# A change to a kernel

A Trainium2 kernel in raw Bass. Each change is traced through the code before it is run; then its result is given, and at the end why.

## The inputs

From the reference program:

~~~python
kernel_name = 'mk_conv_seq_d1_conv_nhwc64_566d78'
_drawn_inputs = setup_inputs
def setup_inputs(seed: int = 0):
    np.random.seed(seed)
    _w = jnp.asarray
    def _rec_inputs():
        import jax
        import jax.numpy as jnp
        _gk = jax.random.key(seed)
        x = 7.22e-05 + 1 * jax.random.normal(jax.random.fold_in(_gk, 1), (8, 128, 128, 64), jnp.float32)
        return x
    x = _rec_inputs()
    def _L0_conv_setup():
        import jax, jax.numpy as jnp
        import numpy as np
        KR = 3
        def _neighborhood(x):
            B, H, W, C = x.shape
            xp = jnp.pad(x, ((0, 0), (1, 1), (1, 1), (0, 0)))
            views = [xp[:, 1 + i:1 + i + H, 1 + j:1 + j + W, :] for i in (-1, 0, 1) for j in (-1, 0, 1)]
            return jnp.stack(views, axis=3)
        def _conv(x, w, b):
            return jax.lax.conv_general_dilated(x, w, window_strides=(1, 1), padding='SAME', dimension_numbers=('NHWC', 'HWIO', 'NHWC')) + b
        key = jax.random.key(seed)
        ks = jax.random.split(key, 10)
        B, H, W, D = (8, 128, 128, 64)
        g = lambda k, shape, fan: jax.random.normal(k, shape, jnp.float32) * np.float32(1.0 / np.sqrt(fan))
        return {'x': jax.random.normal(ks[0], (B, H, W, D), jnp.float32), 'Q_P': g(ks[1], (D, D), D), 'K_P': g(ks[2], (D, D), D), 'V_P': g(ks[3], (D, D), D), 'ff1_kernel': g(ks[4], (3, 3, D, D), 9 * D), 'ff1_bias': jax.random.normal(ks[5], (D,), jnp.float32) * 0.01, 'ff2_kernel': g(ks[6], (3, 3, D, 2 * D), 9 * D), 'ff2_bias': jax.random.normal(ks[7], (2 * D,), jnp.float32) * 0.01, 'ff3_kernel': g(ks[8], (3, 3, 2 * D, D), 9 * 2 * D), 'ff3_bias': jax.random.normal(ks[9], (D,), jnp.float32) * 0.01}
    _L0_conv_all = _L0_conv_setup()
    _L0_conv_in = {k: v for k, v in _L0_conv_all.items() if k in ('Q_P', 'K_P', 'V_P', 'ff1_kernel', 'ff1_bias', 'ff2_kernel', 'ff2_bias', 'ff3_kernel', 'ff3_bias', )}
    del _L0_conv_all
    return {
        "x": x,
        "L0_conv_Q_P": _L0_conv_in["Q_P"],
        "L0_conv_K_P": _L0_conv_in["K_P"],
        "L0_conv_V_P": _L0_conv_in["V_P"],
        "L0_conv_ff1_kernel": _L0_conv_in["ff1_kernel"],
        "L0_conv_ff1_bias": _L0_conv_in["ff1_bias"],
        "L0_conv_ff2_kernel": _L0_conv_in["ff2_kernel"],
        "L0_conv_ff2_bias": _L0_conv_in["ff2_bias"],
        "L0_conv_ff3_kernel": _L0_conv_in["ff3_kernel"],
        "L0_conv_ff3_bias": _L0_conv_in["ff3_bias"],
    }
def setup_inputs(seed=0):
    import zlib
    import numpy as np
    out = dict(_drawn_inputs(seed))
    spreads = {}
    factors = {'L0_conv_ff1_bias': 21.716, 'L0_conv_ff2_bias': 8.0, 'L0_conv_ff3_bias': 8.0}
    for name, (base, spread) in spreads.items():
        noise = np.random.default_rng([zlib.crc32(name.encode()), seed]).standard_normal(out[name].shape)
        drawn = base * np.exp(spread * noise) if base else spread * noise
        out[name] = jnp.asarray(drawn.astype(out[name].dtype))
    for name, factor in factors.items():
        out[name] = (out[name] * factor).astype(out[name].dtype)
    return out
~~~

## The kernel

This version passes the check below. Parts that the changes do not touch are left out, as marked.

~~~python
from contextlib import ExitStack
import concourse.bass as bass
from concourse import mybir
import numpy as np
F32 = mybir.dt.float32
F32R = mybir.dt.float32r
BF16 = mybir.dt.bfloat16
ALU = mybir.AluOpType
ACT = mybir.ActivationFunctionType
AX_X = mybir.AxisListType.X
IMAGES, H, W, C = 8, 128, 128, 64
PAIRS = IMAGES // 2
BAND = 8
# ... lines 14 to 16 left out
PATCH = 8
HALO = PATCH + 2
KEYS = HALO * HALO
PATCHES = W // PATCH
GROUP = 4
GROUPS = PATCHES // GROUP
HALF = PATCHES // 2
WP = W + 2
WT = W // 2
RP = BAND // 2
# ... lines 27 to 32 stand in the diff
LOWER, UPPER = slice(0, C), slice(C, 128)
STREAMS = (2, 1, 0, 3)
PARTS = (slice(1, 3), slice(0, 4, 3))
# ... lines 36 to 42 left out
V, MIX, ASK = 1, 2, 3
# ... lines 44 to 53 left out
def build(nc, x_bands, x_keys, qt2, kt, vbd, w1, w2, w3, b1, b2, b3, window, eye, eye16, out):
    with ExitStack() as ctx:
# ... lines 56 to 59 left out
        def sem(name):
            return ctx.enter_context(nc.semaphore(name))
# ... lines 62 to 65 left out
        w1f = [sb(f"w1f{i}", [128, 4, 2, 128], F32) for i in range(2)]
        w2h = sb("w2h", [128, 4, 4, 128], F32R)
        w2l = sb("w2l", [128, 4, 4, 128], F32R)
        w3f = sb("w3f", [128, 4, 4, 128], F32)
# ... lines 70 to 76 left out
        xc = sb("xc", [128, HALO, WP], F32)
        xs = sb("xs", [128, BAND, W // 2], F32)
        xk = sb("xk", [KEYS, PATCHES, 128], F32)
# ... lines 80 to 82 left out
        expsum = sb("expsum", [128, GROUPS, GROUP], F32)
        expinv = sb("expinv", [128, GROUPS, GROUP], F32)
# ... lines 85 to 90 left out
        m2_sb = sb("m2_sb", [128, 2, RP, 2, WT], F32)
        size = RP * 2 * W
        work = sb("work", [128, 6 * size], F32)
        sums = [work[:, n * size:(n + 1) * size].rearrange("c (s i w) -> c s i w", s=RP, i=2) for n in range(4)]
        sums1 = work[:, 0:size].rearrange("c (n s i w) -> c n s i w", n=2, s=RP, i=2)
        du = work[:, 4 * size:6 * size].rearrange("c (s m i w) -> c s m i w", s=RP, m=4, i=2)
        dt = sb("dt", [128, RP + 1, 4, 2, WT], F32)
        duh = sb("duh", [128, RP + 1, 4, 2, WT], F32R)
# ... lines 99 to 104 stand in the diff
        for slots in (2, 2, 4, 4):
            n = slots * 3 * 128
            raws.append(work[:, at:at + n].rearrange("c (s t n) -> c s t n", s=slots, t=3))
            at += n
        half1 = work[:, at:at + 512].rearrange("c (i s n) -> c i s n", i=2, s=2)
        half2, half3 = (work[:, at + n:at + n + 512].rearrange("c (s n) -> c s n", s=4) for n in (512, 1024))
        w2_mid = dodd[:].rearrange("c s m i w -> c (s m i w)")[:, 0:1024].rearrange("c (m s n) -> c m s n", m=2, s=4)
# ... lines 112 to 118 stand in the diff
        const_in = sem("const_in")
        w1_in = sem("w1_in")
        w2_in = sem("w2_in")
        w3_in = sem("w3_in")
        w1_stage = [sem(f"w1{i}_stage") for i in range(2)]
        w2_stage = sem("w2_stage")
        w3_stage = sem("w3_stage")
        w_ready = sem("w_ready")
        zeroed = sem("zeroed")
        pool_zeroed = sem("pool_zeroed")
        qk_done = sem("qk_done")
        qk_ready = sem("qk_ready")
# ... lines 131 to 136 stand in the diff
        r_ready = sem("r_ready")
        scores_done = sem("scores_done")
        max_done = sem("max_done")
# ... lines 140 to 143 left out
        probt_ready = sem("probt_ready")
        mixed = sem("mixed")
        y_ready = sem("y_ready")
        t_ready = sem("t_ready")
        tile_done = sem("tile_done")
        half_done = sem("half_done")
        conv1_done = sem("conv1_done")
        phase_begun = sem("phase_begun")
# ... lines 152 to 154 left out
        relu_done = sem("relu_done")
# ... lines 156 to 184 left out
        def act_reads(G, which, behind=0):
            return G * ACT_READS + (which + 1 + ACT_READS - ACT_READS * behind - (1 if G is FINAL else 0))
        def middle_read(G, which, behind=0):
            n = {CONV1: 1, CONV3: 3, ODD: 5, EVEN: 6}[which]
            return G * DVE_READS + (n + DVE_READS - DVE_READS * behind - (2 if G is FINAL else 0))
        def outer_read(G, which, behind=0):
            n = {CONV1: 2, CONV3: 4, ODD: 7, EVEN: 8}[which]
            return G * DVE_READS + (n + DVE_READS - DVE_READS * behind - (2 if G is FINAL else 0))
        def relus(G, which, behind=0):
            return G * RELUS + ({CONV1: 1, ODD: 2, EVEN: 3}[which] - RELUS * behind)
        def parts(G, part, behind=0):
# ... lines 196 to 198 left out
        def split_weights(engine, wait, raw, wh, wl, mid, half, stage):
            g0, g1, g2 = (raw[:, :, t] for t in range(3))
            engine.tensor_tensor(half, g0, g2, ALU.add).then_inc(stage, 1)
            wait(stage, 1)
            engine.tensor_tensor(mid[:, 0], half, g1, ALU.add)
            engine.tensor_tensor(mid[:, 1], half, g1, ALU.subtract).then_inc(stage, 1)
            wait(stage, 2)
            engine.tensor_scalar(mid, mid, 0.5, None, ALU.mult)
            engine.tensor_scalar(g2, g2, -1.0, None, ALU.mult).then_inc(stage, 1)
            wait(stage, 3)
            streams = ((0, g0), (1, mid[:, 0]), (2, mid[:, 1]), (3, g2))
            for m, g in streams:
                last = engine.tensor_copy(wh[:, m], g)
            last.then_inc(stage, 1)
            wait(stage, 4)
            for m, g in streams:
                last = engine.tensor_tensor(wl[:, m], g, wh[:, m].bitcast(F32), ALU.subtract)
            return last
        def whole_weights(engine, wait, raw, wf, half, stage):
            g0, g1, g2 = (raw[:, :, t] for t in range(3))
            engine.tensor_tensor(half, g0, g2, ALU.add).then_inc(stage, 1)
            wait(stage, 1)
            engine.tensor_tensor(wf[:, 1], half, g1, ALU.add)
            engine.tensor_tensor(wf[:, 2], half, g1, ALU.subtract).then_inc(stage, 1)
            wait(stage, 2)
            engine.tensor_copy(wf[:, 0], g0)
            engine.tensor_scalar(wf[:, 3], g2, -1.0, None, ALU.mult)
            return engine.tensor_scalar(wf[:, 1:3], wf[:, 1:3], 0.5, None, ALU.mult)
        @block.sync
        def _(sp):
            for dst, src in ((qt_sb, qt2), (kt_sb, kt), (v_sb, vbd), (window_sb, window), (eye_sb, eye),
                             (eye16_sb, eye16)):
# ... lines 231 to 239 stand in the diff
                sp.dma_start(xk[:], x_keys[b]).then_inc(xk_in, 16)
            def load_xr(b):
                for i in range(2):
                    for odd, rows in ((i, LOWER), (1 - i, UPPER)):
                        sp.dma_start(xr[rows, :, i],
                                     x_bands[b][i * C:i * C + C, 1 + odd:1 + BAND:2, 1:1 + W]).then_inc(xr_in, 16)
            def keep(to, at, par, lo):
                for i, rows, image in ((0, FULL, FULL), (1, LOWER, UPPER), (1, UPPER, LOWER)):
                    sp.dma_start(kept[rows, to, at:at + 2, i],
                                 tf[image, par, lo:lo + 2, i, 1:1 + W]).then_inc(carried, 16)
            def keep_first(to, par):
                keep(to, 2, par, 0)
            def keep_last(to, par):
                keep(to, 0, par, 2)
            load_xc(0)
            load_xs(0)
# ... lines 256 to 277 stand in the diff
                sp.wait_ge(out_ready, G + 1)
                first = (G + p) * RP
                if k == 1:
                    to = slots[:, bass.ds(first - RP, 12)].rearrange("c (n s) i w -> c n s i w", s=6)[:, :, 0:2]
                    sp.dma_start(to, sums[CONV3].rearrange("c (n s) i w -> c n s i w", n=2)).then_inc(sent, 16)
                else:
                    sp.dma_start(slots[:, bass.ds(first, hi - lo)], sums[CONV3][:, lo:hi]).then_inc(sent, 16)
            def step(G, p, k, b, par, att):
                if att >= V:
                    sp.wait_ge(t_ready, b * 2 + 2)
                    load_xr(b + 1)
                if att >= ASK:
                    sp.wait_ge(scores_done, b * 8 + 24)
                    load_xs(b + 3)
                    load_xc(b + 3)
                sp.wait_ge(conv1_done, G * 8 + 8)
                sp.dma_start(dt[:, 0:1], dt[:, RP:RP + 1]).then_inc(t_kept, 16)
                if att >= MIX:
                    sp.wait_ge(mixed, b * 2 + 4)
                    load_xk(b + 2)
                sp.wait_ge(tile_done, filled(G, CONV3, 3))
                sp.dma_start(dodd[:, 0:2], dodd[:, RP:RP + 2]).then_inc(v_kept, 16)
                sp.dma_start(deven[:, 0:1], deven[:, RP:RP + 1]).then_inc(v_kept, 16)
                if p is not None:
                    store(G, p, k)
                else:
                    sp.wait_ge(out_ready, G + 1)
                if k != DRAIN:
                    keep_last(k % 2, k % 2)
                if att >= V:
                    keep_first(k % 2, par)
                sp.wait_ge(tile_done, filled(G, EVEN, 3))
                for t in (duh, dul):
                    sp.dma_start(t[:, 0:1].bitcast(F32), t[:, RP:RP + 1].bitcast(F32)).then_inc(u_kept, 16)
            schedule(sp, step)
            store(FINAL, PAIRS - 1, LAST)
            sp.wait_ge(sent, 16 * (FINAL + 2))
            sp.wait_ge(t_kept, 16 * (FINAL + 1))
            sp.wait_ge(u_kept, 32 * (FINAL + 1))
# ... lines 317 to 331 stand in the diff
                        to = (UPPER if rows is LOWER else LOWER) if swap else rows
                        bank = r_banks[to, n].rearrange("c (a r s) -> c a r s", r=PATCH, s=PATCH)
                        nc.tensor.matmul(bank, qk[rows],
                                         band[rows].rearrange("c r (a s) -> c a r s", s=PATCH),
                                         start=True, stop=True).then_inc(done, 1)
            banks = [[both[:, n, 0:GROUP * KEYS].rearrange("q (a n) -> q a n", n=KEYS) for n in range(2)]
                     for both in score_banks]
            def masks(half):
                mask = window_sb[:].rearrange("q (o n) -> q o n", o=1).broadcast_to([128, GROUP, KEYS])
                for n, swap in ((0, False), (1, True)):
# ... lines 342 to 348 stand in the diff
                        for rows in (LOWER, UPPER):
                            to = (UPPER if rows is LOWER else LOWER) if swap else rows
                            mm = nc.tensor.matmul(banks[half][n][to, a], rq[rows, patch],
                                                  xc[rows, :, patch * PATCH:patch * PATCH + HALO],
                                                  start=False, stop=a == GROUP - 1)
                            if a == GROUP - 1:
                                mm.then_inc(scores_done, 1)
            def turn(b, half):
                for a in range(HALF):
                    for n, rows in enumerate((LOWER, UPPER)):
                        last = nc.tensor.transpose(score_banks[half][0:KEYS, n, a * C:(a + 1) * C],
# ... lines 360 to 381 stand in the diff
                lo, hi = pairs1(k)
                if k == 0 and rows is not FULL:
                    lo = 1
                bank = conv_banks[:, i if m in (1, 2) else 2 + i]
                mm = nc.tensor.matmul(bank[(LOWER, UPPER)[o], n * 256 + lo * 64:n * 256 + hi * 64],
                                      w1f[i][rows, m, s, o * C:o * C + C], dt[rows, lo + s:hi + s, m, i],
# ... lines 388 to 390 left out
            def wholes(k, outer, first, ahead=None):
                for n, m in enumerate((0, 3) if outer else (2, 1)):
                    for i in range(2):
                        if ahead and n == i == 1:
                            ahead()
                        for o in ((0,) if k == DRAIN else (0, 1)):
                            tap1(k, i, m, n, FULL, o, o, first and n == 0, n == 1 and (k == DRAIN or not first))
            def quarters(k, outer, first):
                for n, m in enumerate((0, 3) if outer else (2, 1)):
                    for i, rows, o in ((0, LOWER, 0), (0, UPPER, 1), (1, UPPER, 0), (1, LOWER, 1)):
                        if o == 1 or k != DRAIN:
                            tap1(k, i, m, n, rows, o, 1 - o, n == 0 and (first or k == DRAIN), n == 1 and not first)
            def conv3_tile(G, k, j, ahead=None):
                if j == 0:
                    pe.wait_ge(dve_read, middle_read(RUN, EVEN) if G is FINAL else middle_read(G, CONV1))
# ... lines 406 to 409 left out
                bank = conv_banks[:, bank_of(CONV3, j)]
# ... lines 411 to 429 left out
                tap(1, 3, False, True).then_inc(tile_done, 1)
# ... lines 431 to 442 left out
            def begin2(G, k, j, b, att):
# ... lines 444 to 449 left out
                elif j == 2:
                    if att == ASK:
                        pe.wait_ge(probt_ready, b * 2 + 5)
                    elif att == MIX:
                        pe.wait_ge(y_ready, b * 2 + 4)
                    pe.wait_ge(du_high, G * 2 + 2)
                elif j == 3:
                    if att == ASK:
                        pe.wait_ge(probt_ready, b * 2 + 6)
                    elif att:
                        pe.wait_ge(t_ready, b * 2 + 2)
# ... lines 461 to 471 left out
            def end2(G, k, j, ahead=None):
# ... lines 473 to 478 left out
                odd.then_inc(tile_done, 1)
                even.then_inc(tile_done, 1)
            pe.wait_ge(const_in, 16 * 9)
            nc.tensor.matmul(near_banks[:, 0, 0:C], qt_sb[:], kt_sb[:], start=True, stop=True).then_inc(qk_done, 1)
# ... lines 483 to 518 stand in the diff
                    pe.wait_ge(dve_read, middle_read(G, EVEN))
                    if att:
                        pe.wait_ge(dt_done, b * 2 + 2)
                    else:
                        pe.wait_ge(t_kept, G * 16 + 32)
                    if att == ASK:
                        await_r(b + 3)
            def await_v(G, b, att):
                if att:
                    pe.wait_ge(dve_read, outer_read(G, EVEN, 1))
                    pe.wait_ge(y_ready, b * 2 + 2)
                if att == ASK:
                    pe.wait_ge(r_ready, b * 2 + 6)
            def await_turn(b):
                pe.wait_ge(y_ready, b * 2 + 4)
                pe.wait_ge(prob_ready, b * GROUPS + 3 * GROUPS)
            def values_and_scores(b, att):
                if att:
                    v_product(b)
                if att == ASK:
                    masks(0)
                    scores(b + 2, 0)
                    pe.wait_ge(t_ready, b * 2 + 2)
                    pe.sem_inc(phase_begun)
                    masks(1)
                    scores(b + 2, 1)
# ... lines 545 to 551 stand in the diff
                    wholes(k, True, True)
                    quarters(k, True, False)
                else:
                    quarters(k, False, True)
                    wholes(k, False, False, lambda: await_v(G, b, att))
                    if att:
                        v_product(b)
                    quarters(k, True, True)
                    if att == ASK:
                        masks(0)
                        scores(b + 2, 0)
                        pe.wait_ge(t_ready, b * 2 + 2)
                        pe.sem_inc(phase_begun)
# ... lines 565 to 579 stand in the diff
                begin2(G, k, 0, b, att)
                go_on2(G, k, 0)
                begin2(G, k, 1, b, att)
# ... lines 583 to 589 left out
                end2(G, k, 2)
                end2(G, k, 3, lambda: await_next(G, b, att))
            def pair(g0, last=False):
# ... lines 593 to 599 stand in the diff
            pair(RUN - BANDS, True)
            for n, att in enumerate((MIX, V, 0)):
                step(RUN - 3 + n, 2, RUN - 2 + n, att)
            step(RUN, DRAIN, RUN, 0)
            for j in range(4):
                conv3_tile(FINAL, LAST, j)
        @block.scalar
        def _(act):
            def exps(b, g):
                act.wait_ge(max_done, b * GROUPS + (g + 1))
                for a in range(GROUP):
                    last = nc.scalar.activation(prob[:, g, a], score_banks[g // 2][:, g % 2, a * KEYS:(a + 1) * KEYS],
# ... lines 612 to 621 stand in the diff
                               r_banks[:, half].rearrange("c (a n) -> c a n", n=C)).then_inc(r_ready, 1)
            def keep_turned(b, half):
                act.wait_ge(turned, b * 4 + (2 * half + 2))
                nc.scalar.copy(probt[:, half],
                               score_banks[half][0:KEYS].rearrange("n i (a q) -> n i a q", q=C)).then_inc(probt_ready, 1)
# ... lines 627 to 633 left out
            def keep_m2(G, k, which):
                lo, hi = pairs(which, k)
                act.wait_ge(tile_done, filled(G, which, 0))
                if which == CONV3:
                    act.wait_ge(dve_read, middle_read(RUN, EVEN) if G is FINAL else middle_read(G, EVEN, 1))
                else:
                    act.wait_ge(dve_read, middle_read(G, CONV1 if which == ODD else CONV3))
                bank = (conv_banks[:, 0] if which == CONV3 else conv2_bank(which, 0)).rearrange("c (s i w) -> c s i w",
                                                                                                i=2, w=WT)
                nc.scalar.copy(m2_sb[:, which % 2, lo:hi], bank[:, lo:hi]).then_inc(act_read, 1)
            def relu_conv1(G, k):
# ... lines 645 to 647 left out
                to = relued[CONV1]
# ... lines 649 to 654 left out
            def relu_conv2(G, k, which, behind=0):
# ... lines 656 to 658 left out
                to = relued[which]
                if k == DRAIN and which == EVEN:
                    nc.scalar.copy(to[:, 1, :, 1:1 + W], zeros[:, 0])
                nc.scalar.activation(to[:, lo:hi, :, 1:1 + W], sums[which][:, lo:hi], ACT.Relu,
                                     bias=bias[:, 1:2]).then_inc(relu_done, 1)
            def u_high(G, k, part):
                act.wait_ge(d_done[CONV1], parts(G, part))
                if part == 0:
                    act.wait_ge(u_kept, G * 32 + 32)
                streams, n = PARTS[part], new_slots(CONV1, k)
# ... lines 669 to 684 stand in the diff
                    keep_r(b + 2, 0)
                if p is not None:
                    relu_conv2(G, None, ODD, 1)
                if att == ASK:
                    keep_r(b + 2, 1)
# ... lines 690 to 695 stand in the diff
                if att == ASK:
                    exps(b + 2, 1)
                keep_m2(G, k, CONV3)
                if att == ASK:
                    exps(b + 2, 2)
                u_high(G, k, 0)
                if att == ASK:
# ... lines 703 to 718 left out
        def _(dve):
            def max_scores(b, g):
                dve.wait_ge(scores_done, b * 8 + (4 * (g // 2) + 4))
                nc.vector.tensor_reduce(negmax[:, g],
                                        score_banks[g // 2][:, g % 2, 0:GROUP * KEYS].rearrange("q (a n) -> q a n",
                                                                                                n=KEYS),
                                        AX_X, ALU.max, negate=True).then_inc(max_done, 1)
            def scale(b, g):
                dve.wait_ge(exp_done, b * GROUPS + (g + 1))
                nc.vector.reciprocal(expinv[:, g], expsum[:, g]).then_inc(inv_done, 1)
# ... lines 729 to 742 stand in the diff
                lo, hi = pairs3(k)
                dve.wait_ge(dve_read, outer_read(G, CONV3))
                dve.wait_ge(carried, carries(k, b))
# ... lines 746 to 748 left out
            def transform(to, src, slots, part, done):
                if part == 0:
                    x1, x2 = (src[:, 0:slots, :, c:c + W - 1:2] for c in (1, 2))
                    nc.vector.tensor_tensor(to[:, 0:slots, 2], x2, x1, ALU.subtract)
                    nc.vector.tensor_tensor(to[:, 0:slots, 1], x1, x2, ALU.add).then_inc(done, 1)
# ... lines 754 to 757 left out
            def t_inputs(G, b, par, part):
                if part == 0:
                    dve.wait_ge(t_ready, b * 2 + 2)
                    if G is not None:
                        dve.wait_ge(t_kept, G * 16 + 32)
                    else:
                        dve.wait_ge(pool_zeroed, 1)
# ... lines 765 to 770 left out
            def middle(G, k, which):
                lo, hi = pairs(which, k)
                bank = (conv_banks[:, 1] if which == CONV3 else conv2_bank(which, 1)).rearrange("c (s i w) -> c s i w",
# ... lines 774 to 777 left out
                dve.wait_ge(tile_done, filled(G, which, 1))
# ... lines 779 to 787 left out
            def middle1(G, k):
                lo, hi = pairs1(k)
                m1 = conv_banks[:, 0:2, 256 + lo * 64:256 + hi * 64].rearrange("c i (s w) -> c s i w", w=WT)
                m2 = m2_sb[:, 0, lo:hi]
                dve.wait_ge(act_read, act_reads(G, CONV1))
                dve.wait_ge(conv1_done, G * 8 + 4)
                nc.vector.tensor_tensor(sums1[:, 0, lo:hi], m1, m2, ALU.add)
                nc.vector.tensor_tensor(sums1[:, 1, lo:hi], m1, m2, ALU.subtract).then_inc(dve_read, 1)
            def outer1(G, k):
                dve.wait_ge(conv1_done, G * 8 + 8)
                dve.wait_ge(dve_read, middle_read(G, CONV1))
                if k != DRAIN:
                    m03 = conv_banks[:, 2:4].rearrange("c i (s w) -> c s i w", w=WT)
                    both = sums1.rearrange("c n s i w -> c (n s) i w")
                    nc.vector.tensor_tensor(both, m03, both, ALU.add).then_inc(dve_read, 1)
                else:
                    lo, hi = pairs1(k)
                    for n in range(2):
                        m = conv_banks[:, 2:4, n * 256 + lo * 64:n * 256 + hi * 64]
                        last = nc.vector.tensor_tensor(sums1[:, n, lo:hi], m.rearrange("c i (s w) -> c s i w", w=WT),
                                                       sums1[:, n, lo:hi], ALU.add)
                    last.then_inc(dve_read, 1)
            def outer3(G, k):
                lo, hi = pairs3(k)
                dve.wait_ge(tile_done, filled(G, CONV3, 3))
                dve.wait_ge(dve_read, middle_read(G, CONV3))
                for n in range(2):
                    m = conv_banks[:, bank_of(CONV3, 2 + n)].rearrange("c (s i w) -> c s i w", i=2, w=WT)[:, lo:hi]
                    o = sums[CONV3][:, lo:hi, :, n::2]
                    last = nc.vector.tensor_tensor(o, m, o, ALU.add)
                last.then_inc(dve_read, 1)
            def outer(G, k, which, behind=0):
                lo, hi = pairs(which, k)
                m03 = side_banks[:, which == EVEN::2, lo * 128:hi * 128]
                both = sums[which][:, lo:hi].rearrange("c s i (w n) -> c n (s i w)", n=2)
                dve.wait_ge(tile_done, filled(G, which, 3) if not behind else G * FILLS + (fill_of(which, 3) + 1 - FILLS))
                dve.wait_ge(dve_read, middle_read(G, which, behind))
                nc.vector.tensor_tensor(both, m03, both, ALU.add).then_inc(dve_read, 1)
# ... lines 826 to 831 left out
            for c in (0, WP - 1):
                for t in relued.values():
                    nc.vector.memset(t[:, :, :, c:c + 1], 0.0)
                for i in range(2):
                    nc.vector.memset(tf[:, i, :, :, c:c + 1], 0.0)
# ... lines 837 to 878 stand in the diff
                if p is not None:
                    inputs(G, None, EVEN, 1, 1)
                inputs(G, k, CONV1, 0)
                inputs(G, k, CONV1, 1)
                if att == ASK:
                    scale(b + 2, 0)
                middle(G, k, CONV3)
                if att == ASK:
                    scale(b + 2, 1)
                u_low(G, k, 0)
                if att == ASK:
                    scale(b + 2, 2)
# ... lines 891 to 910 left out
        def _(pool):
# ... lines 912 to 917 left out
            for t in (dodd, deven):
                nc.gpsimd.memset(t[:], 0.0)
            for i, (credit, n) in enumerate((
                    (act_read, ACT_READS), (dve_read, DVE_READS), (d_done[CONV1], 2), (d_done[ODD], 2),
                    (d_done[EVEN], 2), (sent, 32), (t_kept, 16), (u_kept, 32), (pool_zeroed, 1))):
                nc.gpsimd.memset(credits[:, i:i + 1], 0.0).then_inc(credit, n)
            pool.wait_ge(w3_in, 16)
            whole_weights(nc.gpsimd, pool.wait_ge, raws[3], w3f, half3, w3_stage).then_inc(w_ready, 1)
def kernel(**inputs):
    import concourse.bacc as bacc
    from concourse.bass_utils import run_bass_kernel_spmd
    given = {n.removeprefix("L0_conv_"): np.asarray(a) for n, a in inputs.items()}
    f32 = np.float32
    padded = np.zeros((PAIRS, 2, H + 2, WP, C), f32)
    padded[:, :, 1:-1, 1:-1] = given["x"].reshape(2, PAIRS, H, W, C).swapaxes(0, 1)
    x_bands = np.zeros((LOADS, 128, HALO, WP), f32)
    x_keys = np.zeros((LOADS, HALO, HALO, PATCHES, 2, C), f32)
# ... lines 935 to 944 left out
    w2 = np.zeros((128, 4, 3, 128), f32)
# ... lines 946 to 986 left out
    for name, a in data.items():
        arrays[name] = np.ascontiguousarray(a)
        args.append(nc.dram_tensor(name, a.shape, mybir.dt.from_np(a.dtype), kind="ExternalInput").ap())
# ... lines 990 to 994 left out
~~~

## The check

Each version is built for the chip and then run in the instruction-level simulator with its race detector on. The run must end, and the outputs must be finite and agree with the reference within bounds. A version can fail by a data race, a semaphore race, a deadlock, NaN or inf, wrong values, a read of memory that it has not written, or a refusal by the build. The simulator fills memory that was never written with NaN and refuses most reads of bytes that still belong to an earlier tile.

## Change 1, to the kernel above

~~~diff
--- before.py
+++ after.py
@@ -27,6 +27,7 @@
 RUN = PAIRS * BANDS
 LOADS = RUN + 1
 FINAL = RUN + 1
+FIRST = 0
 DRAIN, LAST = BANDS, BANDS + 1
 NEG = -3.0e38
 FULL = slice(0, 128)
@@ -99,6 +100,11 @@
         dul = sb("dul", [128, RP + 1, 4, 2, WT], F32R)
         dodd = sb("dodd", [128, RP + 2, 4, 2, WT], F32)
         deven = sb("deven", [128, RP + 1, 4, 2, WT], F32)
+        xc_of, xs_of = [xc], [xs]
+        for t, lo in ((deven, 1), (dodd, 2)):
+            flat = t[:, lo:lo + RP].rearrange("c s m i w -> c (s m i w)")
+            xc_of.append(flat[:, 0:HALO * WP].rearrange("c (r w) -> c r w", w=WP))
+            xs_of.append(flat[:, HALO * WP:HALO * WP + BAND * W // 2].rearrange("c (r w) -> c r w", w=W // 2))
         d_new = {CONV1: du, ODD: dodd[:, 2:RP + 2], EVEN: deven[:, 1:RP + 1]}
         at = 0
         raws = []
@@ -112,7 +118,7 @@
         conv_banks = pb("conv_banks", [128, 4, 512])
         side_banks = pb("side_banks", [128, 4, 512])
         near_banks, far_banks = side_banks[:, 0:2], side_banks[:, 2:4]
-        r_banks = conv_banks[:, 2:4]
+        r_banks, first_banks = conv_banks[:, 2:4], conv_banks[:, 0:2]
         score_banks = (near_banks, far_banks)
         def conv2_bank(which, j):
             return (conv_banks if j < 2 else side_banks)[:, bank_of(which, j % 2)]
@@ -131,6 +137,7 @@
         xc_in = sem("xc_in")
         xk_in = sem("xk_in")
         xr_in = sem("xr_in")
+        early_in = [sem(f"early{b}_in") for b in (1, 2)]
         r_done = [sem(f"r{i}_done") for i in range(2)]
         xs_in = sem("xs_in")
         v_done = sem("v_done")
@@ -231,9 +238,9 @@
                 sp.dma_start(dst[:], src).then_inc(const_in, 16)
             for i, src in enumerate((b1, b2, b3)):
                 sp.dma_start(bias[:, i:i + 1], src).then_inc(const_in, 16)
-            def load_xc(b):
+            def load_xc(b, xc=xc, xc_in=xc_in):
                 sp.dma_start(xc[:], x_bands[b]).then_inc(xc_in, 16)
-            def load_xs(b):
+            def load_xs(b, xs=xs, xs_in=xs_in):
                 for rows, image in ((LOWER, UPPER), (UPPER, LOWER)):
                     sp.dma_start(xs[rows], x_bands[b][image, 1:1 + BAND, 1 + W // 2:1 + W]).then_inc(xs_in, 16)
             def load_xk(b):
@@ -256,22 +263,25 @@
             sp.dma_start(raws[0], w1).then_inc(w1_in, 16)
             for rows, other in ((LOWER, UPPER), (UPPER, LOWER)):
                 sp.dma_start(raws[1][rows], w1[other]).then_inc(w1_in, 16)
+            sp.wait_ge(pool_zeroed, 1)
+            load_xs(1, xs_of[1], early_in[0])
+            load_xc(1, xc_of[1], early_in[0])
             load_xk(0)
-            sp.dma_start(raws[2], w2).then_inc(w2_in, 16)
             load_xr(0)
             sp.dma_start(raws[3], w3).then_inc(w3_in, 16)
-            for b in range(2):
-                sp.wait_ge(scores_done, b * 8 + 8)
-                load_xs(b + 1)
-                load_xc(b + 1)
-                sp.wait_ge(mixed, b * 2 + 2)
-                load_xk(b + 1)
+            load_xs(2, xs_of[2], early_in[1])
+            load_xc(2, xc_of[2], early_in[1])
+            sp.dma_start(raws[2], w2).then_inc(w2_in, 16)
+            sp.wait_ge(scores_done, 8)
+            load_xs(3)
+            load_xc(3)
+            sp.wait_ge(mixed, 2)
+            load_xk(1)
             sp.wait_ge(t_ready, 2)
             load_xr(1)
             keep_first(1, 0)
-            sp.wait_ge(scores_done, 24)
-            load_xs(3)
-            load_xc(3)
+            sp.wait_ge(mixed, 4)
+            load_xk(2)
             slots = out.rearrange("c g s i w -> c (g s) i w")
             def store(G, p, k):
                 lo, hi = pairs3(k)
@@ -317,15 +327,15 @@
             sp.wait_ge(v_kept, 32 * FINAL)
             sp.wait_ge(carried, 48 * 2 * RUN)
             sp.wait_ge(xk_in, 16 * LOADS)
-            sp.wait_ge(xs_in, 32 * LOADS)
+            sp.wait_ge(xs_in, 32 * (LOADS - 2))
             sp.wait_ge(xr_in, 64 * LOADS)
-            sp.wait_ge(xc_in, 16 * LOADS)
+            sp.wait_ge(xc_in, 16 * (LOADS - 2))
         @block.tensor
         def _(pe):
             def await_r(b):
-                pe.wait_ge(xc_in, b * 16 + 16)
-                pe.wait_ge(xs_in, b * 32 + 32)
-            def r_product(b):
+                pe.wait_ge(xc_in, b * 16 - 16)
+                pe.wait_ge(xs_in, b * 32 - 32)
+            def r_product(b, xc=xc, xs=xs):
                 near, far = xc[:, 1:1 + BAND, 1:65], xs[:]
                 for n, band, done, swap in ((0, near, r_done[0], False), (1, far, r_done[1], True)):
                     for rows in (LOWER, UPPER):
@@ -342,7 +352,7 @@
                     for rows in (LOWER, UPPER):
                         to = (UPPER if rows is LOWER else LOWER) if swap else rows
                         nc.tensor.matmul(banks[half][n][to], eye16_sb[rows, rows], mask[rows], start=True, stop=False)
-            def scores(b, half):
+            def scores(b, half, xc=xc):
                 for a in range(GROUP):
                     for n, swap in ((0, False), (1, True)):
                         patch = half * HALF + n * GROUP + a
@@ -360,22 +370,22 @@
                                                    prob[rows, 2 * half + a // GROUP, a % GROUP], eye_sb[rows, rows])
                         if a == HALF - 1:
                             last.then_inc(turned, 1)
-            def mix(b, half):
+            def mix(b, half, banks=near_banks):
                 if half == 0:
                     pe.wait_ge(xk_in, b * 16 + 16)
                 pe.wait_ge(probt_ready, b * 2 + (half + 1))
                 for a in range(HALF):
                     patch = half * HALF + a
                     for i, image in enumerate((LOWER, UPPER)):
-                        last = nc.tensor.matmul(near_banks[image, half, a * C:(a + 1) * C], xk[:, patch, image],
+                        last = nc.tensor.matmul(banks[image, half, a * C:(a + 1) * C], xk[:, patch, image],
                                                 probt[:, half, i if a < GROUP else 1 - i, a], start=True, stop=True)
                 last.then_inc(mixed, 1)
-            def v_product(b):
+            def v_product(b, banks=far_banks):
                 moving = y[:].rearrange("c a (r s) -> c a r s", s=PATCH)
                 for odd in range(2):
                     for i, image in ((1, UPPER), (0, LOWER)):
                         to = UPPER if odd != i else LOWER
-                        bank = far_banks[to, i].rearrange("c (a r s) -> c a r s", r=RP, s=PATCH)
+                        bank = banks[to, i].rearrange("c (a r s) -> c a r s", r=RP, s=PATCH)
                         mm = nc.tensor.matmul(bank, v_sb[image, image], moving[image, :, odd::2], start=True, stop=True)
                         mm.then_inc(v_done, 1)
             def tap1(k, i, m, n, rows, o, s, start, stop):
@@ -483,36 +493,40 @@
             pe.wait_ge(qk_ready, 1)
             pe.wait_ge(xc_in, 16)
             pe.wait_ge(xs_in, 32)
-            for b in range(3):
-                if b:
-                    await_r(b)
-                    pe.wait_ge(r_ready, b * 2)
-                    pe.sem_inc(phase_begun)
-                r_product(b)
-                if b:
-                    pe.wait_ge(probt_ready, b * 2)
-                    pe.sem_inc(phase_begun)
+            def masked_scores(b):
                 masks(0)
-                pe.wait_ge(r_ready, b * 2 + 1)
-                scores(b, 0)
+                scores(b, 0, xc_of[b])
                 masks(1)
-                pe.wait_ge(r_ready, b * 2 + 2)
-                scores(b, 1)
+                scores(b, 1, xc_of[b])
+            def turns(b):
                 for half in range(2):
                     pe.wait_ge(prob_ready, b * GROUPS + (2 * half + 2))
                     turn(b, half)
-                if b < 2:
-                    pe.wait_ge(probt_ready, b * 2 + 2)
-                    mix(b, 0)
-                    mix(b, 1)
-                    pe.wait_ge(y_ready, b * 2 + 2)
-                if b == 0:
-                    v_product(0)
-                    pe.wait_ge(t_ready, 2)
-            pe.wait_ge(w_ready, 3)
-            pe.wait_ge(pool_zeroed, 1)
-            pe.wait_ge(probt_ready, 6)
+            r_product(0, xc_of[0], xs_of[0])
+            pe.wait_ge(r_ready, 2)
+            masked_scores(0)
+            pe.wait_ge(early_in[0], 48)
+            r_product(1, xc_of[1], xs_of[1])
+            turns(0)
+            pe.wait_ge(probt_ready, 2)
+            mix(0, 0, first_banks)
+            mix(0, 1, first_banks)
+            pe.wait_ge(r_ready, 4)
+            masked_scores(1)
+            pe.wait_ge(y_ready, 2)
+            v_product(0, first_banks)
+            pe.wait_ge(early_in[1], 48)
+            r_product(2, xc_of[2], xs_of[2])
+            turns(1)
+            pe.wait_ge(probt_ready, 4)
+            pe.wait_ge(t_ready, 2)
+            mix(1, 0, first_banks)
+            mix(1, 1, first_banks)
+            pe.wait_ge(r_ready, 6)
+            masked_scores(2)
+            pe.wait_ge(w_ready, 1)
             pe.wait_ge(dt_done, 2)
+            pe.wait_ge(y_ready, 4)
             await_r(3)
             def await_next(G, b, att):
                 if G is not RUN:
@@ -545,7 +559,17 @@
             def step(G, k, b, att):
                 if att == ASK:
                     r_product(b + 2)
-                if k in (0, DRAIN):
+                if G is FIRST:
+                    wholes(k, False, True)
+                    quarters(k, False, False)
+                    pe.wait_ge(r_ready, b * 2 + 6)
+                    wholes(k, True, True)
+                    quarters(k, True, False)
+                    turns(2)
+                    pe.wait_ge(y_ready, b * 2 + 2)
+                    pe.wait_ge(probt_ready, 6)
+                    values_and_scores(b, att)
+                elif k in (0, DRAIN):
                     wholes(k, False, True, lambda: await_v(G, b, att))
                     quarters(k, False, False)
                     values_and_scores(b, att)
@@ -565,15 +589,22 @@
                         masks(1)
                         scores(b + 2, 1)
                     wholes(k, True, False)
-                conv3_tile(G, k, 0)
-                conv3_tile(G, k, 1)
+                if G is not FIRST:
+                    conv3_tile(G, k, 0)
+                    conv3_tile(G, k, 1)
                 if att >= MIX:
                     if att == ASK:
                         pe.wait_ge(exp_done, b * GROUPS + (2 * GROUPS + 2))
                     mix(b + 1, 0)
                     mix(b + 1, 1)
-                conv3_tile(G, k, 2)
-                conv3_tile(G, k, 3, (lambda: await_turn(b)) if att == ASK else None)
+                if G is FIRST:
+                    pe.wait_ge(w_ready, 3)
+                    for _ in range(4):
+                        pe.sem_inc(tile_done)
+                    await_turn(b)
+                else:
+                    conv3_tile(G, k, 2)
+                    conv3_tile(G, k, 3, (lambda: await_turn(b)) if att == ASK else None)
                 if att == ASK:
                     turn(b + 2, 0)
                     turn(b + 2, 1)
@@ -593,7 +624,7 @@
                 step(g0 + 1, 1, g0 + 2, ASK)
                 with pe.Fori(0, BANDS - 2 - (3 if last else 0)) as h:
                     step(g0 + h + 2, 2, g0 + h + 3, ASK)
-            step(0, 0, 1, ASK)
+            step(FIRST, 0, 1, ASK)
             for p in range(PAIRS - 1):
                 pair(p * BANDS)
                 step(p * BANDS + BANDS, 0, p * BANDS + (BANDS + 1), ASK)
@@ -612,10 +643,10 @@
                                                 ACT.Exp, bias=negmax[:, g, a:a + 1],
                                                 accum_out=expsum[:, g, a:a + 1])
                 last.then_inc(exp_done, 1)
-            def keep_y(b, half):
+            def keep_y(b, half, banks=near_banks):
                 act.wait_ge(mixed, b * 2 + (half + 1))
                 nc.scalar.copy(y[:, half * HALF:half * HALF + HALF],
-                               near_banks[:, half].rearrange("c (a n) -> c a n", n=C)).then_inc(y_ready, 1)
+                               banks[:, half].rearrange("c (a n) -> c a n", n=C)).then_inc(y_ready, 1)
             def keep_r(b, half):
                 act.wait_ge(r_done[half], b * 2 + 2)
                 nc.scalar.copy(rq[:, half * HALF:half * HALF + HALF],
@@ -669,16 +700,23 @@
                 nc.scalar.copy(duh[:, 1:n + 1, streams], du[:, 0:n, streams]).then_inc(du_high, 1)
             act.wait_ge(const_in, 16 * 9)
             act.wait_ge(zeroed, 1)
-            for b in range(3):
+            nc.scalar.copy(expinv[:, 0], expsum[:, 0])
+            def both(keep, b, *banks):
                 for half in range(2):
-                    keep_r(b, half)
-                for g in range(GROUPS):
-                    exps(b, g)
-                for half in range(2):
-                    keep_turned(b, half)
-                if b < 2:
-                    for half in range(2):
-                        keep_y(b, half)
+                    keep(b, half, *banks)
+            both(keep_r, 0)
+            for g in range(GROUPS):
+                exps(0, g)
+            both(keep_r, 1)
+            both(keep_turned, 0)
+            both(keep_y, 0, first_banks)
+            for g in range(GROUPS):
+                exps(1, g)
+            both(keep_r, 2)
+            both(keep_turned, 1)
+            both(keep_y, 1, first_banks)
+            for g in range(GROUPS):
+                exps(2, g)
             act.wait_ge(pool_zeroed, 1)
             def step(G, p, k, b, par, att):
                 if att == ASK:
@@ -690,6 +728,8 @@
                 if p is not None:
                     relu_conv2(G, None, EVEN, 1)
                 keep_u2(G, k)
+                if p is None:
+                    both(keep_turned, 2)
                 if att == ASK:
                     exps(b + 2, 0)
                 relu_conv1(G, k)
@@ -729,14 +769,14 @@
                 dve.wait_ge(inv_done, b * GROUPS + (g + 1))
                 inv = expinv[:, g].rearrange("q (a o) -> q a o", o=1).broadcast_to([128, GROUP, KEYS])
                 nc.vector.tensor_tensor(prob[:, g], prob[:, g], inv, ALU.mult).then_inc(prob_ready, 1)
-            def add_x(k, b, par, i):
+            def add_x(k, b, par, i, banks=far_banks):
                 if i == 1:
                     dve.wait_ge(v_done, b * 4 + 4)
                     dve.wait_ge(xr_in, b * 64 + 64)
                     if k is not None:
                         dve.wait_ge(carried, carries(k, b))
                 o = tf[:, par, :, i, 1:1 + W].rearrange("c r (a s) -> c r a s", s=PATCH)
-                v = far_banks[:, i].rearrange("c (a r s) -> c r a s", r=RP, s=PATCH)
+                v = banks[:, i].rearrange("c (a r s) -> c r a s", r=RP, s=PATCH)
                 x = xr[:, :, i].rearrange("c r (a s) -> c r a s", s=PATCH)
                 nc.vector.tensor_tensor(o, v, x, ALU.add).then_inc(t_ready, 1)
             def finish(G, k, b):
@@ -837,42 +877,47 @@
             nc.vector.memset(expsum[:], 0.0).then_inc(zeroed, 1)
             dve.wait_ge(qk_done, 1)
             nc.vector.tensor_copy(qk[:], near_banks[:, 0, 0:C]).then_inc(qk_ready, 1)
-            def attend(b):
-                for g in range(GROUPS):
-                    max_scores(b, g)
-                for g in range(GROUPS):
-                    scale(b, g)
-            attend(0)
+            for g in range(GROUPS):
+                max_scores(0, g)
             dve.wait_ge(w1_in, 48)
-            for i in range(2):
-                last = whole_weights(nc.vector, dve.wait_ge, raws[i], w1f[i], half1[:, i], w1_stage[i])
-            last.then_inc(w_ready, 1)
-            add_x(None, 0, 0, 1)
-            add_x(None, 0, 0, 0)
-            attend(1)
-            dve.wait_ge(w2_in, 16)
-            dve.wait_ge(pool_zeroed, 1)
-            split_weights(nc.vector, dve.wait_ge, raws[2], w2h, w2l, w2_mid, half2, w2_stage).then_inc(w_ready, 1)
-            attend(2)
-            dve.wait_ge(w_ready, 3)
+            whole_weights(nc.vector, dve.wait_ge, raws[0], w1f[0], half1[:, 0], w1_stage[0])
+            for g in range(GROUPS):
+                scale(0, g)
+            whole_weights(nc.vector, dve.wait_ge, raws[1], w1f[1], half1[:, 1], w1_stage[1]).then_inc(w_ready, 1)
+            for g in range(GROUPS):
+                max_scores(1, g)
+            add_x(None, 0, 0, 1, first_banks)
+            add_x(None, 0, 0, 0, first_banks)
             for part in range(2):
                 t_inputs(None, 0, 0, part)
+            for g in range(GROUPS):
+                scale(1, g)
+            for g in range(GROUPS):
+                max_scores(2, g)
+            dve.wait_ge(w2_in, 16)
+            split_weights(nc.vector, dve.wait_ge, raws[2], w2h, w2l, w2_mid, half2, w2_stage).then_inc(w_ready, 1)
+            for g in range(GROUPS):
+                scale(2, g)
             def step(G, p, k, b, par, att):
                 if p is not None:
                     outer(G, None, ODD, 1)
                     outer(G, None, EVEN, 1)
                     inputs(G, None, ODD, 0, 1)
                     inputs(G, None, ODD, 1, 1)
+                if p is None:
+                    middle1(G, k)
+                    outer1(G, k)
                 if att:
                     add_x(k, b, par, 1)
                     add_x(k, b, par, 0)
                 if p is not None:
                     inputs(G, None, EVEN, 0, 1)
-                middle1(G, k)
+                    middle1(G, k)
                 if att == ASK:
                     max_scores(b + 2, 0)
                     max_scores(b + 2, 1)
-                outer1(G, k)
+                if p is not None:
+                    outer1(G, k)
                 if att == ASK:
                     max_scores(b + 2, 2)
                     max_scores(b + 2, 3)
~~~

### Trace

1. Hunks in order.
 - `FIRST = 0`.
 - `xc_of`, `xs_of`: views in `deven[:, 1:5]` and `dodd[:, 2:6]`.
 - `first_banks` = conv banks 0 and 1; new `early_in` semaphores.
 - SP: early loads 1 and 2, reordered w2/w3 loads, final counts with `LOADS - 2`.
 - PE: `await_r` offsets, `xc`/`xs`/`banks` arguments, new prologue, `phase_begun` increments dropped, waits on `w_ready` and `pool_zeroed` changed, a FIRST branch without conv3 but with four `sem_inc(tile_done)`.
 - ACT: a copy into `expinv`, reordered prologue, `keep_turned` of load 2 moved into the step.
 - DVE: prologue reordered, `w_ready, 3` wait dropped, `middle1`/`outer1` moved for the first step.

2. Sizes. Four slots hold 4·4·2·64 = 2048 elements; a band needs 10·130 + 8·64 = 1812, so it fits. `w2_mid` takes `dodd` elements 0 to 1023, which are slots 0 and 1; the load for band 2 starts at slot 2. They are disjoint.

3. Early loads. SP does `sp.wait_ge(pool_zeroed, 1)`, whose increment follows the Pool memsets of `dodd` and `deven`. Each `early_in` gets 16+16+16 = 48, and PE waits 48 before `r_product(1)` and `r_product(2)`. This closes.

4. Steady counts. `xc_in` is 16 after load 0 and 32 after load 3; `await_r(3)` asks 48-16 = 32. `xs_in` asks 64 and gets 32+32. Load 3 overwrites `xc` after `scores_done` 8, the last matmul of `scores(0)`. The final waits count 63 loads: 0 and 3 to 64. These agree.

5. Are the carried rows now wrong? `dodd[:, 0:2]` receives slots 4 and 5 at G=0, now image data where zeros stood; `deven` slot 0 likewise. At G=17, k=1 the same code meets rows of the previous pair there, and store at k=1 puts two slots into the previous group. Finite stale data is thus handled as in every later pair, as far as the printed lines show (the conv3 taps are left out). The tail, elements 1812 to 2047, is zeroed by Pool.

6. FIRST skips conv3, while ACT and DVE still read its conv banks. Banks 0 and 1 were fully written by mix (2 halves × 8·64 columns, both images), banks 2 and 3 by `r_product`. The reads give finite values, and the store is skipped because `p is None`. The `sem_inc` is a sequencer instruction, which the Trainium skill says is no completion signal; but relu of conv1 comes before `keep_m2` on ACT, and `outer1` already waited `conv1_done` 8 before it.

7. Prologue cycle check.
 - PE: scores 0, r 1, turns 0 (needs DVE `scale(0)`), mix 0, scores 1, v 0, r 2, turns 1, mix 1, scores 2.
 - ACT: keep_r 0, exps 0, keep_r 1, keep_turned 0, keep_y 0, exps 1, keep_r 2, keep_turned 1, keep_y 1, exps 2.
 - - DVE: max 0, w1 for `raws[0]`, scale 0, w1 for `raws[1]`, max 1, add_x 0, t inputs, scale 1, max 2, w2, scale 2.
 Every wait looks backwards: `probt_ready` 2 then 4, `y_ready` 2 then 4, `t_ready` 2. In FIRST, b=1: `r_ready` 8, `prob_ready` 12, `probt_ready` 6, `y_ready` 4. DVE does `outer1` before `add_x`, so v_product after conv1 causes no cycle.
 Four `phase_begun` increments are gone; no printed line waits on that semaphore.

8. Reuse. `rq` is rewritten by keep_r 1 after `r_done`, later on PE than `scores(0)`. The Trainium skill says matmuls complete in program order. `prob` is rewritten by exps 1 after `turned` 4. `negmax` is rewritten by max 1 after scale 0 waited `exp_done`. Mix 1 writes `first_banks` after `t_ready` 2. All ordered. The added ACT copy reads `expsum`, zeroed before `zeroed`; DVE rewrites `expinv[:, 0]` after `exp_done` 1, later on the FIFO ACT queue.

9. `pe.wait_ge(pool_zeroed, 1)` was removed. PE waits `dt_done` 2, which follows DVE's own `pool_zeroed` wait in `t_inputs`. The credits are ordered for PE.

10. `w_ready`. It has three increments: DVE after w1, DVE after w2, and Pool after w3 (`whole_weights(... w3f ...).then_inc(w_ready, 1)`). Formerly every printed wait asked for 3, the full total, so order was irrelevant. Now `pe.wait_ge(w_ready, 1)` means w1. Pool waits only `w3_in` and its own `w3_stage`, and nothing orders Pool's increment against DVE's first. Can Pool's increment satisfy this wait? As a count, it can arrive first. PE is nevertheless safe for w1 by another path: `t_ready` 2 comes from `add_x`, behind the w1 increment on DVE. So the value of `w1f` is not at risk; the semaphore wait itself asks for a partial count, with w2 and w3 unordered around it.

11. DVE's dropped wait `w_ready, 3`. `raws` offsets are 0, 768, 1536, 3072; `raws[3]` is work 3072 to 4607 and `half3` 5632 to 6143. `du` is 4096 to 6143. In FIRST, DVE runs `inputs(G, k, CONV1, 0)`, which writes `du` slot 0 (4096 to 4607), bytes Pool reads as `raws[3]`. What orders Pool first? PE's `w_ready, 3` stands before the four tile_done increments, which gate `middle(G, k, CONV3)`; that comes after `inputs` on DVE. The chain to `inputs` is conv1, `outer1` and relu; the only `w_ready` wait on it is the 1 of step 10. The waits inside `inputs` and `relu_conv1` are left out. On the printed lines, Pool's reads have no full edge to that write, so a data race may also stand here. With real timing Pool probably finishes long before, since w3 loads early.

12. Weighing. Buffers, counts and cycles hold. The weak place is `w_ready`: a partial count over increments of two unordered engines, met on PE before the first `du` write. The `du` write is the second fault, and hangs on the same wait. The forecast is that the semaphore wait is refused as a race; the data race on `work` comes next. A pass remains possible, because w1 is ordered by `t_ready`, and joining all increments seen would cover Pool.

Verdict before the run: it fails with a semaphore race (chance of passing: 33 in 100).

### Result

The version failed with a data race.

~~~text
RaceCondition: Single-core race (core 0)
WRITE(work) without proper synchronization with prior op READ(work) which is Pool instruction #26, but this WRITE is only synchronized with Pool instructions through #22.
Prior Instruction I-8469 :  PL TensorTensor out=[dt.float32@w3f_set+1024:[[2048, 128], [1, 512]]] in=[dt.float32@work_set+5632:[[6144, 128], [1, 512]], dt.float32@work_set+3200:[[6144, 128], [384, 4], [1, 128]]] op=AluOpType.subtract  update:S[w3_stage]++1
Current Instruction I-6875 : DVE TensorTensor wait:S[relu_done]>=1 out=[dt.float32@work_set+4352:[[6144, 128], [512, 4], [1, 128]]] in=[dt.float32@relued0_set+2:[[1040, 128], [130, 8], [2, 64]], dt.float32@relued0_set+1:[[1040, 128], [130, 8], [2, 64]]] op=AluOpType.subtract 
~~~

## Trying a fix

Step 11 found it: Pool #26 is the read of `half3` (work 5632) and `raws[3]`; the DVE write at 4352 is `du`, known only through Pool #22. DVE needs Pool's weight increment first; step 10's partial `w_ready` count gets its own semaphore.

~~~diff
--- before.py
+++ after.py
@@ -130,4 +130,5 @@
         w2_stage = sem("w2_stage")
         w3_stage = sem("w3_stage")
+        w1_ready = sem("w1_ready")
         w_ready = sem("w_ready")
         zeroed = sem("zeroed")
@@ -525,5 +526,5 @@
             pe.wait_ge(r_ready, 6)
             masked_scores(2)
-            pe.wait_ge(w_ready, 1)
+            pe.wait_ge(w1_ready, 1)
             pe.wait_ge(dt_done, 2)
             pe.wait_ge(y_ready, 4)
@@ -599,5 +600,5 @@
                     mix(b + 1, 1)
                 if G is FIRST:
-                    pe.wait_ge(w_ready, 3)
+                    pe.wait_ge(w_ready, 2)
                     for _ in range(4):
                         pe.sem_inc(tile_done)
@@ -884,5 +885,5 @@
             for g in range(GROUPS):
                 scale(0, g)
-            whole_weights(nc.vector, dve.wait_ge, raws[1], w1f[1], half1[:, 1], w1_stage[1]).then_inc(w_ready, 1)
+            whole_weights(nc.vector, dve.wait_ge, raws[1], w1f[1], half1[:, 1], w1_stage[1]).then_inc(w1_ready, 1)
             for g in range(GROUPS):
                 max_scores(1, g)
@@ -899,4 +900,5 @@
             for g in range(GROUPS):
                 scale(2, g)
+            dve.wait_ge(w_ready, 2)
             def step(G, p, k, b, par, att):
                 if p is not None:
~~~

`w_ready` now has two increments, DVE's for w2 and Pool's for w3, and both waits ask for both, so DVE is ordered behind Pool before any `du` write. PE's first convolution waits on `w1_ready`, which has one producer. Pool depends only on its load and its own stages, so no cycle arises. The risks are a left-out wait on the old total of 3 and a later fault in the first step that this race hid. Chance of passing: 76 in 100.

The patched version passed the check.

The run confirms that ordering DVE behind both `w_ready` increments removes the race, and that no left-out line needed the old total of 3; the patched version was not run on a chip. The patch cures the fault. Its wait stands earlier than needed: `middle1`, `outer1`, `add_x` and `max_scores` of the first step now wait for Pool's w3 work too, though as printed none of them touches its bytes. By the printed lines, a wait just before `inputs(G, k, CONV1, 0)` would also do. The `w1_ready` split was not tested alone.

## Why change 1 failed

The rule comes from the message and the Trainium skill's architecture page: engines run in parallel, and unsynchronized access to the same memory is a real hazard. Before the change, two waits held DVE back: its own `dve.wait_ge(w_ready, 3)`, and PE's wait for the same total ahead of the first convolution.

On a chip a late Pool would build wrong `w3f`; an early one would do no harm. Which happens was not run.

The trace in hindsight. Step 11 reached the race, but hedged: "a data race may also stand here". Step 12 then ranked it below the `w_ready` count and said it "hangs on the same wait". That is only half true: a count of 3 at that wait would have ordered Pool through `conv1_done`, but an exact w1 wait gives DVE no edge from Pool's w3 work. Nor would joining every increment up to `w_ready, 1` cover Pool on all schedules, because DVE's own w1 increment meets it. The removed `dve.wait_ge(w_ready, 3)`, with nothing put before `inputs`, showed it.

Step 11 also says `du` slot 0, 4096 to 4607; the call writes all its slots, first stream 2, so it reaches `half3` as well.

Step 10's ambiguity of `pe.wait_ge(w_ready, 1)` is not in the code: PE has waited `t_ready` 2 before it, and that comes behind the w1 increment on DVE. Pool's increment is ordered after neither the wait nor DVE's w1 increment, but the w1 increment has landed by then whatever Pool does. The run reported only the data race, so it does not show a semaphore race there. In the patched version PE waits on `w1_ready`, which has one producer.

To carry over. When a change drops an engine's wait on another engine's setup work, list the scratch bytes that work still reads or writes and find an edge to this engine's first write of them; a wait kept later on a third engine does not supply it when that write waits on nothing that the third engine issues behind it.
